# A change to a kernel

A Trainium2 kernel in Tile for eight cores. Each change is traced through the code before it is run; then its result is given, and at the end why.

## The inputs

From the reference program:

~~~python
kernel_name = 'mk_adaln_d1_jaxref_r8_0d9c51'
~~~

The reference program's inputs, by name, type and shape, before any split over the cores:

~~~text
L0_attn_x: bfloat16 [2, 1024, 256]
L0_attn_Wq: bfloat16 [256, 256]
L0_attn_bq: bfloat16 [256]
L0_attn_Wk: bfloat16 [256, 256]
L0_attn_bk: bfloat16 [256]
L0_attn_Wv: bfloat16 [256, 256]
L0_attn_bv: bfloat16 [256]
L0_attn_Wo: bfloat16 [256, 256]
L0_attn_bo: bfloat16 [256]
L0_ffn_gate_w: bfloat16 [32, 256]
L0_ffn_w1: bfloat16 [32, 256, 176]
L0_ffn_w2: bfloat16 [32, 176, 256]
L0_ffn_w3: bfloat16 [32, 256, 176]
L0_ffn_sw1: bfloat16 [256, 352]
L0_ffn_sw2: bfloat16 [352, 256]
L0_ffn_sw3: bfloat16 [256, 352]
L0_c: bfloat16 [2, 256]
L0_wmod: bfloat16 [256, 1536]
~~~

## The kernel

This version passes the check below. Parts that the changes do not touch are left out, as marked.

~~~python
import numpy as np
import concourse.bass as bass
import concourse.tile as tile
from concourse import mybir
import ml_dtypes
BF = mybir.dt.bfloat16
F32 = mybir.dt.float32
ACTF = mybir.ActivationFunctionType
ALU = mybir.AluOpType
AX = mybir.AxisListType
GROUPS = [list(range(8))]
NE = 32
NI = 176
CAP = 256.0
TINY = float(np.finfo(np.float32).tiny)
def input_shard_spec():
    ax = ("core_a", "core_b", "hbm")
    return {
        "L0_attn_x": (None, ax, None),
        "L0_attn_Wq": (None, ax),
        "L0_attn_Wk": (None, ax),
        "L0_attn_Wv": (None, ax),
        "L0_attn_bq": (ax,),
        "L0_attn_bk": (ax,),
        "L0_ffn_w1": (ax, None, None),
        "L0_ffn_w3": (ax, None, None),
    }
# ... lines 28 to 57 left out
    ident = np.eye(128, dtype=np.float32)
    neg = -30000.0
    mkk = np.tril(np.full((128, 128), neg, np.float32), -1)
# ... lines 61 to 69 left out
def kernel(tc, ins, outs):
# ... lines 71 to 80 left out
    with ExitStack() as st:
        sb = st.enter_context(tc.sbuf_pool(name="sb", bufs=1))
        wk = st.enter_context(tc.sbuf_pool(name="wk", bufs=2))
        ps = st.enter_context(tc.psum_pool(name="ps", bufs=1))
        BANK = 2048
        def scores_tile(name):
            return ps.tile([128, 1024], F32, name=name, tag="S", bufs=2, offset=0)
        def hidden_tile(name):
            return ps.tile([128, 1024], F32, name=name, tag="hh", bufs=3, offset=0)
        def bank(name, tag, k, bufs=1, dt=F32):
            return ps.tile([128, 512 if dt == F32 else 1024], dt, name=name, tag=tag, bufs=bufs, offset=k * BANK)
        def coll(dst, src, **kw):
            with tc.collective(replica_groups=GROUPS, shared_outs=[dst], sems=1) as cc:
                (r,) = cc.sems
                inc = cc.remote_dma_broadcast_einops(dst, src, remote_sem=r, **kw)
                cc.wait_inc(r, inc, acquire=[dst])
        wz = sb.tile([128, 512], BF, name="wz")
        nc.vector.memset(wz[:], 0.0)
        xo = sb.tile([128, 2, 256], BF, name="xo")
        nc.sync.dma_start(out=xo[:], in_=x.rearrange("b p d -> p b d"))
        c2 = sb.tile([2, 256], BF, name="c2")
        nc.scalar.dma_start(out=c2[:], in_=ins["L0_c"][:, :])
        mats = sb.tile([128, 6, 128], BF, name="mats")
        nc.sync.dma_start(out=mats[:], in_=mats_d[:, :, :])
        ident, mkk, ones, tri, sel, mkq = [mats[:, i, :] for i in range(6)]
        wmod = sb.tile([128, 2, 1536], BF, name="wmod")
        wmsrc = ins["L0_wmod"].rearrange("(j p) m -> p j m", p=128)
        nc.sync.dma_start(out=wmod[:, :, 0:512], in_=wmsrc[:, :, 0:512])
        auxl = sb.tile([128, 128], BF, name="auxl")
        nc.vector.memset(auxl[:], 0.0)
        brow = sb.tile([1, 2, 32], BF, name="brow")
        wqkv = sb.tile([128, 3, 2, 32], BF, name="wqkv")
# ... lines 113 to 116 left out
        w13m = sb.tile([128, 2, 4, 2, NI], BF, name="w13m")
        w13src = [ins["L0_ffn_" + n].rearrange("e (p j) i -> p e j i", j=2) for n in ["w1", "w3"]]
        pid = nc.sync.partition_id()
        auxr = sb.tile([128, 1024], BF, name="auxr")
        nc.vector.memset(auxr[:], 0.0)
        nc.sync.dma_start(out=auxr[0:7, :], in_=auxr_d[bass.ds(pid, 1), :, :].rearrange("g p t -> p (g t)"))
        wo = sb.tile([128, 2, 256], BF, name="wo")
        bvc = sb.tile([128, 2], BF, name="bvc")
        bor = sb.tile([1, 256], BF, name="bor")
        gw = sb.tile([32, 256], BF, name="gw")
        cwt = sb.tile([128, 2, 16], F32, name="cwt")
        negi = sb.tile([128, 32], F32, name="negi")
        def load_small(_):
            return [
                nc.sync.dma_start(out=w13m[:, 1], in_=w13src[1]),
                nc.sync.dma_start(out=wmod[:, :, 512:1536], in_=wmsrc[:, :, 512:1536]),
                nc.sync.dma_start(out=wo[:], in_=ins["L0_attn_Wo"].rearrange("(j p) m -> p j m", p=128)),
                nc.sync.dma_start(out=bvc[:], in_=ins["L0_attn_bv"].rearrange("(j p) -> p j", p=128)),
                nc.sync.dma_start(out=bor[:], in_=ins["L0_attn_bo"].rearrange("(o m) -> o m", o=1)),
                nc.sync.dma_start(out=gw[:], in_=ins["L0_ffn_gate_w"][:, :]),
                nc.sync.dma_start(out=cwt[:], in_=cw_d[bass.ds(pid, 1), :, :, :].rearrange("g p a k -> p (g a) k")),
                nc.sync.dma_start(out=negi[:], in_=negi_d[:, :]),
            ]
        w13 = [sb.tile([128, 4, 8, 352], BF, name="w13q%d" % q) for q in range(2)]
        w13o = [sb.tile([128, 4, 352], BF, name="w13o%d" % q) for q in range(2)]
        w2s = sb.tile([128, 47, 256], BF, name="w2s")
        sw13 = sb.tile([128, 2, 2, 352], BF, name="sw13")
        w2flat = ins["L0_ffn_w2"].rearrange("e i d -> (e i) d").rearrange("(p c) d -> p c d", c=44)
        def load_shared(_):
            return [nc.sync.dma_start(out=sw13[:, wi], in_=ins["L0_ffn_" + n].rearrange("(p j) i -> p j i", j=2))
                    for wi, n in enumerate(["sw1", "sw3"])] + [
                nc.sync.dma_start(out=w2s[:, 44:46, :], in_=ins["L0_ffn_sw2"][0:256, :].rearrange("(c p) d -> p c d", p=128)),
                nc.sync.dma_start(out=w2s[0:96, 46, :], in_=ins["L0_ffn_sw2"][256:352, :])]
        def load_w2(q):
            c = slice(0, 11) if q == 0 else slice(11, 44)
            return [nc.sync.dma_start(out=w2s[:, c, :], in_=w2flat[:, c, :])]
        def own_w13(q, wi, copy):
            for j in range(2):
                copy(out=w13o[q][:, 2 * wi + j, :].rearrange("p (e k c) -> p e k c", e=4, k=4),
                     in_=w13m[:, wi, :, j, :].rearrange("p e (k c) -> p e k c", k=4)[:, :, :, 22 * q:22 * q + 22])
        def send_w13(q, wi, n=1):
            coll(w13[q][:, 2 * wi:2 * wi + 2 * n], w13o[q][:, 2 * wi:2 * wi + 2 * n], repeat="R p a f -> S p a R f")
        mrk = sb.tile([1, 8], BF, name="mrk")
        def gated(slot, src, loads):
            m = nc.gpsimd.tensor_copy(out=mrk[:, slot:slot + 1], in_=src)
            for fn, i in loads:
                for d in fn(i):
                    tc.add_manual_dep(d.ins, m.ins.name, mybir.DependencyInfo(mybir.DependencyClass.Sync, mybir.DependencyReason.DATA), reason="weights behind the exchange")
        done = {}
        heap = []
        def start(t, gen):
            heap.append([t, len(heap), gen])
        def run():
            waiting = []
            now = 0.0
            while heap or waiting:
# ... lines 173 to 180 left out
                if isinstance(r, str):
                    if r in done:
                        heap.append([now, i, gen])
                    else:
                        waiting.append((r, i, gen))
                elif r is not None:
                    heap.append([now + r, i, gen])
                for w in [w for w in waiting if w[0] in done]:
                    waiting.remove(w)
                    heap.append([now, w[1], w[2]])
        def half(name, dt=F32, late=False):
            t = bank(name, "ml", 7) if late else bank(name, "m", 5, 3)
            return t[:] if dt == F32 else t[:].bitcast(dt)
        st.enter_context(tc.manual_schedule())
        junk = sb.tile([1, 8], F32, name="junk")
        nc.vector.memset(junk[:], 0.0)
        nc.scalar.activation(junk[:], junk[:], ACTF.Tanh)
        mhalf = sb.tile([128, 8], F32, name="mhalf")
        nc.vector.memset(mhalf[:], -0.5)
        wqp = sb.tile([128, 2, 128], BF, name="wqp")
        nc.vector.memset(wqp[:], 0.0)
        vau, kz = [], []
        for b in range(2):
            v = sb.tile([128, 8, 2, 17], BF, name="vau%d" % b)
            nc.vector.memset(v[:], 1.0)
            vau.append(v)
            kz.append(sb.tile([128, 2, 1024], BF, name="kz%d" % b))
        nc.gpsimd.memset(kz[0][:], 0.0)
        th = sb.tile([2, 256], F32, name="th")
# ... lines 210 to 212 left out
        sc = sb.tile([2, 256], BF, name="sc")
        def rstd(dst, var):
            nc.vector.tensor_scalar_add(out=dst, in0=var, scalar1=1e-5)
            nc.gpsimd.tensor_tensor(out=dst, in0=dst, in1=mhalf[:, 0:dst.shape[1]], op=ALU.pow)
        def warm(n):
            pw = half("pw")
            for i in range(n):
                nc.tensor.matmul(pw, lhsT=wz[:, 0:128], rhs=wz[:], start=True, stop=True)
        stt = sb.tile([128, 2, 6], F32, name="stt")
        mv = sb.tile([128, 2, 2], F32, name="mv")
        rs = sb.tile([128, 2], F32, name="rs")
# ... lines 224 to 227 left out
        rstd(rs[:], mv[:, :, 1])
        nc.gpsimd.memset(kz[1][:], 0.0)
        nc.vector.scalar_tensor_tensor(out=th[:], in0=th[:], scalar=1.0, in1=c2[:], op0=ALU.add, op1=ALU.mult)
        nc.vector.tensor_scalar_mul(out=sc[:], in0=th[:], scalar1=0.5)
        warm(7)
        ptp = half("ptp", BF)
        for j in range(2):
            nc.tensor.transpose(ptp[:, 4 * j:4 * j + 2], sc[:, j * 128:(j + 1) * 128], ident[0:2, 0:2])
        scT = sb.tile([128, 2, 2], BF, name="scT")
        nc.vector.tensor_copy(out=scT[:], in_=ptp[:, 0:8].rearrange("p (j k) -> p j k", j=2)[:, :, 0:2])
        xn = sb.tile([128, 2, 256], BF, name="xn")
        for b in range(2):
            nc.vector.tensor_scalar(out=xn[:, b, :], in0=xo[:, b, :], scalar1=mv[:, b, 0:1], scalar2=rs[:, b:b + 1], op0=ALU.subtract, op1=ALU.mult)
        pm1 = half("pm1")
        for k in range(4):
            for j in range(2):
                nc.tensor.matmul(pm1[:, 2 * k:2 * k + 2], lhsT=wmod[:, j, k * 128:(k + 1) * 128], rhs=scT[:, j, :], start=j == 0, stop=j == 1)
        sac = sb.tile([128, 2, 2], F32, name="sac")
        cac = sb.tile([128, 2, 2], F32, name="cac")
        pm1v = pm1[:, 0:8].rearrange("p (k j r) -> p k j r", k=2, j=2)
        nc.vector.tensor_copy(out=sac[:], in_=pm1v[:, 0])
        nc.vector.tensor_scalar_add(out=cac[:], in0=pm1v[:, 1], scalar1=1.0)
        scB = sb.tile([128, 2, 2, 128], BF, name="scB")
        for j in range(2):
            nc.gpsimd.tensor_copy(out=scB[:, j], in_=scT[:, j, :].unsqueeze(2).to_broadcast([128, 2, 128]))
        hTall = []
        for b in range(2):
            pt = half("pt", BF)
            hTo = sb.tile([128, 2, 128], BF, name="hTo%d" % b)
            for j in range(2):
                nc.tensor.transpose(pt[:, j * 128:(j + 1) * 128], xn[:, b, j * 128:(j + 1) * 128], ident)
            for j in range(2):
                if b == 0:
                    nc.vector.tensor_scalar(out=hTo[:, j, :], in0=pt[:, j * 128:(j + 1) * 128], scalar1=cac[:, j, b:b + 1], scalar2=sac[:, j, b:b + 1], op0=ALU.mult, op1=ALU.add)
                else:
                    nc.scalar.activation(hTo[:, j, :], pt[:, j * 128:(j + 1) * 128], ACTF.Identity, scale=cac[:, j, b:b + 1], bias=sac[:, j, b:b + 1])
            ha = sb.tile([128, 8, 256], BF, name="hTall%d" % b)
            hTall.append((ha, hTo))
        def gather_h(b):
            ha, hTo = hTall[b]
            coll(ha[:], hTo[:].rearrange("p j t -> p (j t)"), repeat="R p f -> S p R f")
# ... lines 269 to 279 left out
        auxt = sb.tile([128, 1024], BF, name="auxt")
        for hf in range(2):
            cs = slice(hf * 512, hf * 512 + 512)
            paux = scores_tile("paux")
            nc.tensor.matmul(paux[:, 0:512], lhsT=auxl[:, :], rhs=auxr[:, cs], start=True, stop=True)
            nc.scalar.copy(auxt[:, cs], paux[:, 0:512])
        gab = sb.tile([128, 2, 2, 256], F32, name="gab")
        sbc = sb.tile([128, 2, 2], F32, name="sbc")
        cbc = sb.tile([128, 2, 2], F32, name="cbc")
        gT = sb.tile([128, 2, 32], BF, name="gT")
        bvf = sb.tile([128, 2], F32, name="bvf")
        gs = sb.tile([128, 2, 256], F32, name="gs")
        g2 = sb.tile([128, 2, 256], F32, name="g2")
        def gains(gi, off):
            pg = half("pg", late=gi == 1)
            for b in range(2):
                for j in range(2):
                    nc.tensor.matmul(pg[:, b * 256:(b + 1) * 256], lhsT=scB[:, j, b], rhs=wmod[:, j, off:off + 256], start=j == 0, stop=j == 1)
            pgv = pg.rearrange("p (b d) -> p b d", b=2)
            if gi == 0:
                nc.vector.tensor_scalar_mul(out=g2[:], in0=pgv, scalar1=2.0)
                yield 1.0
            else:
                nc.scalar.activation(g2[:], pgv, ACTF.Copy, scale=2.0)
                yield "h2T1"
                yield 0.4
            nc.vector.tensor_scalar(out=gs[:], in0=g2[:], scalar1=0.0, scalar2=-0.5, op0=ALU.is_ge, op1=ALU.add)
            yield 1.0 + 0.6 * gi
            nc.vector.scalar_tensor_tensor(out=g2[:], in0=g2[:], scalar=-1.0, in1=g2[:], op0=ALU.mult, op1=ALU.max)
            yield 1.0 + 0.6 * gi
            nc.vector.scalar_tensor_tensor(out=gab[:, gi], in0=g2[:], scalar=0.5, in1=gs[:], op0=ALU.max, op1=ALU.mult)
            done["gains%d" % gi] = 1
        def mod2():
            yield from gains(0, 512)
        def mod2b():
            pm2 = half("pm2")
            for k, off in enumerate([768, 1024]):
                for jd in range(2):
                    for j in range(2):
                        nc.tensor.matmul(pm2[:, (2 * k + jd) * 2:(2 * k + jd) * 2 + 2],
                                         lhsT=wmod[:, j, off:off + 256].rearrange("p (q j) -> p j q", j=2)[:, jd, :],
                                         rhs=scT[:, j, :], start=j == 0, stop=j == 1)
            pm2v = pm2[:, 0:8].rearrange("p (k j r) -> p k j r", k=2, j=2)
            nc.vector.tensor_copy(out=sbc[:], in_=pm2v[:, 0])
            nc.vector.tensor_scalar_add(out=cbc[:], in0=pm2v[:, 1], scalar1=1.0)
            yield 0.8
            pgt = half("pgt", BF)
            for j in range(2):
                nc.tensor.transpose(pgt[:, j * 32:(j + 1) * 32], gw[:, :].rearrange("e (q j) -> e j q", j=2)[:, j, :], ident[0:32, 0:32])
            nc.vector.tensor_copy(out=gT[:], in_=pgt[:, 0:64].rearrange("p (j e) -> p j e", j=2))
            yield 0.8
            nc.vector.tensor_copy(out=bvf[:], in_=bvc[:])
            done["mod2"] = 1
        def mod3():
            yield "exp1"
            yield 0.05
            yield from gains(1, 1280)
        ENG = [mybir.EngineType.PE, mybir.EngineType.Activation, mybir.EngineType.DVE]
        qT = [sb.tile([128, 1024], BF, name="qk%d" % b) for b in range(2)]
        kT = kz
        sq = [sb.tile([128, 1024], BF, name="sq%d" % b) for b in range(2)]
        oks = [sb.tile([1, 1], mybir.dt.int32, name="ok%d" % b) for b in range(2)]
        def qkv(b):
            ha = hTall[b][0]
            pqks = []
            for hf in range(2):
                cs = slice(hf * 512, hf * 512 + 512)
                pqk = half("pqk")
                if b == 0:
                    nc.tensor.matmul(pqk, lhsT=auxl[:, :], rhs=auxr[:, cs], start=True, stop=False)
                for j in range(2):
                    nc.tensor.matmul(pqk.rearrange("p (r t) -> p r t", r=4), lhsT=wqp[:, j, :],
                                     rhs=ha[:, 4 * hf:4 * hf + 4, j * 128:(j + 1) * 128], start=b == 1 and j == 0, stop=j == 1)
                if b == 0:
                    nc.vector.tensor_copy(out=qT[b][:, cs], in_=pqk)
                    nc.scalar.copy(kT[b][0:32, 0, cs], pqk[64:96, :])
                    pqks.append(pqk)
                else:
                    nc.vector.tensor_tensor(out=qT[b][:, cs], in0=pqk, in1=auxt[:, cs], op=ALU.add)
                yield 0.7
            if b == 0:
                for hf in range(2):
                    cs = slice(hf * 512, hf * 512 + 512)
                    nc.vector.tensor_copy(out=kT[b][32:64, 1, cs], in_=pqks[hf][96:128, :])
            else:
                for h in range(2):
                    nc.gpsimd.tensor_copy(out=kT[b][32 * h:32 * h + 32, h, :], in_=qT[b][64 + 32 * h:96 + 32 * h, :])
            pv = half("pv")
            for t in range(8):
                for j in range(2):
                    nc.tensor.matmul(pv[:, t * 32:(t + 1) * 32], lhsT=ha[:, t, j * 128:(j + 1) * 128], rhs=wqkv[:, 2, j], start=j == 0, stop=j == 1)
            nc.vector.tensor_copy(out=vau[b][:, :, :, 0:16], in_=pv[:, 0:256].rearrange("p (t h r) -> p t h r", t=8, h=2))
            done["qkv%d" % b] = 1
        def scores_ok(b):
            yield "qkv%d" % b
            nc.vector.tensor_tensor(out=sq[b][:], in0=qT[b][:], in1=qT[b][:], op=ALU.mult)
            yield 1.2
            pn = half("pn")
            for t in range(8):
                nc.tensor.matmul(pn[:, t * 4:t * 4 + 4], lhsT=sq[b][:, t * 128:(t + 1) * 128], rhs=sel[:, 0:4], start=True, stop=True)
            mx = sb.tile([128, 2], BF, name="mx%d" % b)
            nc.vector.tensor_reduce(out=mx[:], in_=pn[:, 0:32].rearrange("p (t w h) -> p w t h", w=2, h=2), axis=AX.XY, op=ALU.max)
            yield 1.2
            for w in range(2):
                nc.tensor.matmul(pn[0:1, 128 + w * 128:256 + w * 128], lhsT=mx[:, w:w + 1], rhs=ident, start=True, stop=True)
            m1 = sb.tile([1, 2], F32, name="m1%d" % b)
            nc.vector.tensor_reduce(out=m1[:], in_=pn[0:1, 128:384].rearrange("p (w t) -> p w t", w=2), axis=AX.X, op=ALU.max)
            nc.vector.scalar_tensor_tensor(out=m1[:, 0:1], in0=m1[:, 0:1], scalar=1.0, in1=m1[:, 1:2], op0=ALU.mult, op1=ALU.mult)
            nc.vector.tensor_scalar(out=oks[b][:], in0=m1[:, 0:1], scalar1=57600.0, scalar2=None, op0=ALU.is_le)
            done["ok%d" % b] = 1
        def true_max(b, sp):
            mcol = wk.tile([128, 8, 128], BF, name="mcol", bufs=1)
            nc.vector.memset(mcol[:], 0.0)
            for h in range(2):
                for qi in range(8):
                    n = (qi + 1) * 128
                    mf = wk.tile([128, 2], F32, name="mf")
                    for c0 in range(0, n, 512):
                        w = min(512, n - c0)
                        nc.tensor.matmul(sp[:, 0:w], lhsT=qT[b][:, qi * 128:(qi + 1) * 128], rhs=kT[b][:, h, c0:c0 + w], start=True, stop=True)
                        if c0 + w == n:
                            nc.vector.tensor_tensor(out=sp[:, w - 128:w], in0=sp[:, w - 128:w], in1=mkq, op=ALU.add)
                        nc.vector.tensor_reduce(out=mf[:, c0 // 512:c0 // 512 + 1], in_=sp[:, 0:w], axis=AX.X, op=ALU.max)
                    if n > 512:
                        nc.vector.tensor_tensor(out=mf[:, 0:1], in0=mf[:, 0:1], in1=mf[:, 1:2], op=ALU.max)
                    c = 32 * h + 20
                    nc.vector.tensor_copy(out=mcol[:, qi, c:c + 1], in_=mf[:, 0:1])
                    nc.vector.tensor_tensor(out=mcol[:, qi, c + 1:c + 2], in0=mf[:, 0:1], in1=mcol[:, qi, c:c + 1], op=ALU.subtract)
            for hf in range(2):
                for t in range(4):
                    nc.tensor.matmul(sp[:, t * 128:(t + 1) * 128], lhsT=mcol[:, 4 * hf + t, :], rhs=ident, start=True, stop=True)
                hs = slice(hf * 512, hf * 512 + 512)
                nc.vector.tensor_tensor(out=qT[b][:, hs], in0=qT[b][:, hs], in1=sp[:, 0:512], op=ALU.subtract)
        def attend_true_max(b, ctx, pcs):
            sp = half("tm")
            true_max(b, sp)
            cx = wk.tile([64, 1024], BF, name="cx", bufs=1)
            nc.vector.memset(cx[:], 0.0)
            for c in range(2):
                for h in range(2):
                    for ki in range(4 * c + 4):
# ... lines 421 to 426 left out
                        p = wk.tile([128, 1024], BF, name="pTs", tag="pT%d" % (7 + ki % 2), bufs=1)
# ... lines 428 to 434 left out
            for h in range(2):
                rlf = wk.tile([128, 8], F32, name="rlf")
# ... lines 437 to 439 left out
        ctxs = [sb.tile([128, 8, 32], BF, name="ctx%d" % b) for b in range(2)]
        COMBOS = [[(0, 0)], [(0, 1), (0, 7)], [(0, 2), (0, 6)], [(0, 3), (0, 5)], [(0, 4), (1, 4)],
                  [(1, 0)], [(1, 1), (1, 7)], [(1, 2), (1, 6)], [(1, 3), (1, 5)]]
        VALUES = [[(0, 0)], [(0, 1), (0, 7)], [(0, 2), (0, 6)], [(0, 3), (0, 5)], [(0, 4)],
                  [(1, 0), (1, 4)], [(1, 1), (1, 7)], [(1, 2), (1, 6)], [(1, 3), (1, 5)]]
        def attend(b):
            q, ctx = qT[b], ctxs[b]
            yield "qkv%d" % b
            if b:
                yield "exp0"
                yield "ok1"
                okr = nc.values_load(oks[1][0:1, 0:1], engines=[mybir.EngineType.PE, mybir.EngineType.DVE])
                with tc.If(okr < 1):
                    true_max(1, half("tm"))
            pT = {}
            pcv = []
            def scores(ci):
                sp = scores_tile("sp")
                off = 0
                for h, ki in COMBOS[ci]:
                    n = 1024 - ki * 128
                    c0 = 0
                    while c0 < n:
                        w = min(n - c0, 512 - (off + c0) % 512)
                        first = c0 == 0
                        nc.tensor.matmul(sp[:, off + c0:off + c0 + w], lhsT=kT[b][:, h, ki * 128:(ki + 1) * 128],
                                         rhs=q[:, ki * 128 + c0:ki * 128 + c0 + w], start=True, stop=not first)
                        if first:
                            nc.tensor.matmul(sp[:, off:off + 128], lhsT=ident, rhs=mkk, start=False, stop=True)
                        c0 += w
                    off += n
                p = wk.tile([128, 1024], BF, name="pT%d" % ci, tag="pT%d" % ci, bufs=1)
                nc.scalar.activation(p[:, 0:off], sp[:, 0:off], ACTF.Exp, scale=0.25)
                off = 0
                for h, ki in COMBOS[ci]:
                    pT[(h, ki)] = p[:, off:off + 1024 - ki * 128]
                    off += 1024 - ki * 128
            left = [[ki + 1 for ki in range(8)] for _ in range(2)]
            def values(h, ki):
                for qi in range(ki, 8):
                    left[h][qi] -= 1
                    nc.tensor.matmul(pcv[h][:, qi, :], lhsT=pT[(h, ki)][:, (qi - ki) * 128:(qi - ki + 1) * 128],
                                     rhs=vau[b][:, ki, h, :], start=False, stop=not any(map(sum, left)))
            for ci in range(9):
                scores(ci)
                yield 0.95
                if ci == 2:
                    if b:
                        yield "ctx0"
                    pctx = bank("pctx", "pctx", 4)
                    pcv += [pctx[:, 136 * h:136 * h + 136].rearrange("p (t r) -> p t r", t=8) for h in range(2)]
                    nc.tensor.matmul(pctx[:, 0:272], lhsT=wz[:, 0:128], rhs=wz[:, 0:272], start=True, stop=False)
                if ci > 1:
                    for h, ki in VALUES[ci - 2]:
                        values(h, ki)
            done["exp%d" % b] = 1
            for ci in (7, 8):
                yield 0.1 if b else 0.95
                for h, ki in VALUES[ci]:
                    values(h, ki)
            pv4 = pctx[:, 0:272].rearrange("p (h t r) -> p t h r", h=2, t=8)
            rl = wk.tile([128, 8, 2], F32, name="rl")
            nc.vector.reciprocal(out=rl[:], in_=pv4[:, :, :, 16])
# ... lines 503 to 511 left out
        x1 = sb.tile([128, 2, 256], F32, name="x1")
        h2T = [sb.tile([128, 2, 128], BF, name="h2T%d" % b) for b in range(2)]
        wg = [sb.tile([128, 32], F32, name="wg%d" % b) for b in range(2)]
        wrep = [sb.tile([128, 128], BF, name="wrep%d" % b) for b in range(2)]
        cna = [sb.tile([128, 8, 32], BF, name="cna%d" % b) for b in range(2)]
        def mid(b):
            yield "ctx%d" % b
            cr = sb.tile([128, 8, 32], BF, name="cr%d" % b)
            coll(cr[:], ctxs[b][:], rearrange="R p S f -> S p R f")
            if b == 0:
                send_w13(1, 0, 2)
            else:
                done["cr1"] = 1
            yield 1.6 + 1.8 * b
            cT = sb.tile([128, 256], BF, name="cT%d" % b)
            pct = half("pct", BF, late=b == 1)
            for j in range(2):
                nc.tensor.transpose(pct[:, j * 128:(j + 1) * 128], cr[:, 4 * j:4 * j + 4, :].rearrange("p r f -> p (r f)"), ident)
            yield "mod2"
            for j in range(2):
                nc.vector.tensor_scalar_add(out=cT[:, j * 128:(j + 1) * 128], in0=pct[:, j * 128:(j + 1) * 128], scalar1=bvf[:, j:j + 1])
            yield 0.7 + 1.9 * b
            po = half("po", late=b == 1)
            nc.tensor.matmul(po[:, 0:256], lhsT=ones[0:1, :], rhs=bor[:, :], start=True, stop=False)
            for j in range(2):
                nc.tensor.matmul(po[:, 0:256], lhsT=cT[:, j * 128:(j + 1) * 128], rhs=wo[:, j, :], start=False, stop=j == 1)
            xx = x1[:, b, :]
            nc.vector.tensor_tensor(out=xx, in0=po[:, 0:256], in1=gab[:, 0, b, :], op=ALU.mult)
            nc.vector.tensor_tensor(out=xx, in0=xx, in1=xo[:, b, :], op=ALU.add)
            stt = sb.tile([128, 6], F32, name="sttb%d" % b)
            mv = sb.tile([128, 2], F32, name="mvb%d" % b)
            rs = sb.tile([128, 1], F32, name="rsb%d" % b)
# ... lines 544 to 548 left out
            xn2 = sb.tile([128, 2, 128], BF, name="xn2%d" % b)
            nc.vector.tensor_scalar(out=xn2[:].rearrange("p j q -> p q j"), in0=xx, scalar1=mv[:, 0:1], scalar2=rs[:], op0=ALU.subtract, op1=ALU.mult)
            yield 1.3 + 0.3 * b
            pt2 = half("pt2", BF, late=b == 1)
            for j in range(2):
                nc.tensor.transpose(pt2[:, j * 128:(j + 1) * 128], xn2[:, j, :], ident)
            for j in range(2):
                nc.vector.tensor_scalar(out=h2T[b][:, j, :], in0=pt2[:, j * 128:(j + 1) * 128],
                                        scalar1=cbc[:, j, b:b + 1], scalar2=sbc[:, j, b:b + 1], op0=ALU.mult, op1=ALU.add)
            done["h2T%d" % b] = 1
            yield 0.9 + 0.8 * b
            plg = half("plg", late=b == 1)
            for j in range(2):
                nc.tensor.matmul(plg[:, 0:32], lhsT=h2T[b][:, j, :], rhs=gT[:, j, :], start=j == 0, stop=j == 1)
            ew = sb.tile([128, 32], F32, name="ew%d" % b)
            mk = sb.tile([128, 32], BF, name="mk%d" % b)
            m8 = sb.tile([128, 8], F32, name="m8%d" % b)
            nm = sb.tile([128, 1], F32, name="nm%d" % b)
            ssum = sb.tile([128, 1], F32, name="ssum%d" % b)
            key = sb.tile([128, 32], F32, name="key%d" % b)
            nc.vector.tensor_reduce(out=nm[:], in_=plg[:, 0:32], axis=AX.X, op=ALU.max, negate=True)
            nc.scalar.activation(ew[:], plg[:, 0:32], ACTF.Exp, bias=nm[:], accum_out=ssum[:])
            done["ew%d" % b] = 1
# ... lines 572 to 576 left out
            nc.vector.max(out=m8[:], in_=key[:])
            nc.vector.tensor_scalar(out=mk[:], in0=key[:], scalar1=m8[:, 5:6], scalar2=None, op0=ALU.is_ge)
            yield 1.6
            pcn = half("pcn", late=b == 1)
            nc.tensor.matmul(pcn[:, 0:32], lhsT=ones, rhs=mk[:], start=True, stop=True)
            nc.tensor.matmul(pcn[:, 32:64], lhsT=tri, rhs=mk[:], start=True, stop=True)
            cnt = sb.tile([128, 32], BF, name="cnt%d" % b)
            bas = sb.tile([128, 32], F32, name="bas%d" % b)
            bas2 = sb.tile([128, 32], F32, name="basl%d" % b)
            nc.vector.tensor_copy(out=cnt[:], in_=pcn[:, 0:32])
            nc.vector.tensor_copy(out=bas2[:], in_=pcn[:, 32:64])
            coll(cna[b][:], cnt[:], repeat="R p f -> S p R f")
            done["cna%d" % b] = 1
            nc.vector.tensor_tensor(out=wg[b][:], in0=ew[:], in1=mk[:], op=ALU.mult)
            yield 1.3 + 0.3 * b
            tmpc = sb.tile([128, 32, 8 + 8 * b], F32, name="tmpc%d" % b)
# ... lines 593 to 599 left out
            wgb = sb.tile([128, 32, 4], BF, name="wgb%d" % b)
            nc.vector.scalar_tensor_tensor(out=wgb[:], in0=bas[:].unsqueeze(2).to_broadcast([128, 32, 4]), scalar=CAP, in1=wg[b][:].unsqueeze(2).to_broadcast([128, 32, 4]), op0=ALU.is_lt, op1=ALU.mult)
            yield 1.0 - 0.4 * b
            pwr = half("pwr", late=True)
            nc.tensor.matmul(pwr[:, 0:128], lhsT=wgb[:].rearrange("p e k -> p (e k)"), rhs=ident, start=True, stop=True)
            nc.vector.tensor_copy(out=wrep[b][:], in_=pwr[:, 0:128])
            done["wg%d" % b] = 1
        every = sb.tile([128, 2, 8, 256], BF, name="every")
        def experts(b):
            yield "h2T%d" % b
            yield "moe0" if b else "ctx1"
            if b == 0:
                yield "ew0"
            slots, hid = {}, {}
            st8 = {"n": 0}
            def lhs(wi, j, c):
                if c >= 44:
                    w = min(128, 352 - (c - 44) * 128)
                    return sw13[:, wi, j, (c - 44) * 128:(c - 44) * 128 + w], w
                return w13[c // 22][:, 2 * wi + j].rearrange("p r f -> p (r f)")[:, c % 22:2816:22], 128
            def chunks(g):
                return [44, 45, 46] if g == 0 else list(range(4 * g - 4, 4 * g))
            def l1(g):
                hh = hidden_tile("hh")
                for wi in range(2):
                    for i, c in enumerate(chunks(g)):
                        for j in range(2):
                            lw, w = lhs(wi, j, c)
                            nc.tensor.matmul(hh[0:w, wi * 512 + i * 128:wi * 512 + (i + 1) * 128], lhsT=lw, rhs=h2T[b][:, j, :], start=j == 0, stop=j == 1)
                sl = wk.tile([128, 512], BF, name="silu", bufs=3)
                if g == 0:
                    nc.scalar.activation(sl[:, 0:256], hh[:, 0:256], ACTF.Silu)
                    nc.scalar.activation(sl[0:96, 256:384], hh[0:96, 256:384], ACTF.Silu)
                else:
                    nc.scalar.activation(sl[:], hh[:, 0:512], ACTF.Silu)
                slots[g] = (hh, sl)
            def gate(g):
                hh, sl = slots.pop(g)
                hw = wk.tile([128, 512], BF, name="hw", bufs=12)
                hid[g] = hw
                if g == 0:
                    nc.vector.tensor_tensor(out=hw[:, 0:256], in0=hh[:, 512:768], in1=sl[:, 0:256], op=ALU.mult)
                    nc.vector.tensor_tensor(out=hw[0:96, 256:384], in0=hh[0:96, 768:896], in1=sl[0:96, 256:384], op=ALU.mult)
                else:
                    nc.vector.tensor_tensor(out=hw[:], in0=hh[:, 512:1024], in1=sl[:], op=ALU.mult)
            def route(g):
                hv = hid[g][:].rearrange("p (c t) -> p c t", c=4)
                eng = nc.vector if b else nc.gpsimd
                eng.tensor_tensor(out=hv, in0=hv, in1=wrep[b][:].unsqueeze(1).to_broadcast([128, 4, 128]), op=ALU.mult)
            def l2(g):
                hw = hid.pop(g)
                for i, c in enumerate(chunks(g)):
                    w = 96 if c == 46 else 128
                    nc.tensor.matmul(y[:, 0:256], lhsT=hw[0:w, i * 128:(i + 1) * 128], rhs=w2s[0:w, c, :], start=st8["n"] == 0, stop=st8["n"] == 46)
                    st8["n"] += 1
            LAG = 4 if b else 5
            y = None
            known = False
            routed = 1
            for n in range(12 + LAG):
                if n < 12:
                    l1(n)
                if n >= LAG and not known:
                    yield "wg%d" % b
                    known = True
# ... lines 665 to 671 left out
                if n > LAG:
                    if y is None:
                        yield "y0" if b else "ctx1"
                        y = bank("y", "y", 6)
                    l2(n - LAG - 1)
                if n == 11:
                    done["moe%d" % b] = 1
                yield 1.58 if LAG < n < 12 else 1.1 if n < 12 else 0.35
            l2(11)
            assert st8["n"] == 47
            yield "gains1"
            yo = wk.tile([128, 256], F32, name="yo")
            ob = wk.tile([128, 256], BF, name="ob")
# ... lines 685 to 688 left out
            ov = out[b].rearrange("(r p) d -> p r d", p=128)
            nc.sync.dma_start(out=ov[:, 0:4], in_=every[:, b, 0:4, :])
            (nc.scalar if b else nc.sync).dma_start(out=ov[:, 4:8], in_=every[:, b, 4:8, :])
        def w_first():
            yield "qkv0"
            for wi in range(2):
                own_w13(0, wi, nc.vector.tensor_copy)
            send_w13(0, 0, 2)
            gated(0, hTall[1][0][0:1, 0, 0:1], [(load_shared, 0), (load_w2, 0)])
            yield 7.0
            for wi in range(2):
                own_w13(1, wi, nc.gpsimd.tensor_copy)
            yield "cna0"
            gated(2, cna[0][0:1, 0, 0:1], [(load_w2, 1)])
        start(18.4, qkv(0))
        start(20.6, attend(0))
        start(18.0, w_first())
        start(22.4, scores_ok(0))
        start(23.8, qkv(1))
        start(22.4, scores_ok(1))
        start(25.0, attend(1))
        start(21.7, mod2())
        start(22.2, mod2b())
        start(33.5, mod3())
        start(28.0, mid(0))
        start(30.0, mid(1))
# ... lines 715 to 718 left out
~~~

## The check

Each version is built for the chip and then run in the instruction-level simulator with its race detector on. The run must end, and the outputs must be finite and agree with the reference within bounds. A version can fail by a data race, a semaphore race, a deadlock, NaN or inf, wrong values, a read of memory that it has not written, or a refusal by the build. The simulator fills memory that was never written with NaN and refuses most reads of bytes that still belong to an earlier tile. Tile gives a tile its slot at its first write; tiles of one tag take their slots in the order in which the code first writes them, while other ready work may be reordered; a deadlock over slots is found when the kernel is built.

## Change 1, to the kernel above

~~~diff
--- before.py
+++ after.py
@@ -83,10 +83,8 @@
         wk = st.enter_context(tc.sbuf_pool(name="wk", bufs=2))
         ps = st.enter_context(tc.psum_pool(name="ps", bufs=1))
         BANK = 2048
-        def scores_tile(name):
-            return ps.tile([128, 1024], F32, name=name, tag="S", bufs=2, offset=0)
-        def hidden_tile(name):
-            return ps.tile([128, 1024], F32, name=name, tag="hh", bufs=3, offset=0)
+        def big(name):
+            return ps.tile([128, 1024], F32, name=name, tag="S", bufs=3, offset=0)
         def bank(name, tag, k, bufs=1, dt=F32):
             return ps.tile([128, 512 if dt == F32 else 1024], dt, name=name, tag=tag, bufs=bufs, offset=k * BANK)
         def coll(dst, src, **kw):
@@ -142,14 +140,16 @@
         w2s = sb.tile([128, 47, 256], BF, name="w2s")
         sw13 = sb.tile([128, 2, 2, 352], BF, name="sw13")
         w2flat = ins["L0_ffn_w2"].rearrange("e i d -> (e i) d").rearrange("(p c) d -> p c d", c=44)
-        def load_shared(_):
+        def load_sw13(_):
             return [nc.sync.dma_start(out=sw13[:, wi], in_=ins["L0_ffn_" + n].rearrange("(p j) i -> p j i", j=2))
-                    for wi, n in enumerate(["sw1", "sw3"])] + [
+                    for wi, n in enumerate(["sw1", "sw3"])]
+        def load_sw2(_):
+            return [
                 nc.sync.dma_start(out=w2s[:, 44:46, :], in_=ins["L0_ffn_sw2"][0:256, :].rearrange("(c p) d -> p c d", p=128)),
                 nc.sync.dma_start(out=w2s[0:96, 46, :], in_=ins["L0_ffn_sw2"][256:352, :])]
         def load_w2(q):
-            c = slice(0, 11) if q == 0 else slice(11, 44)
-            return [nc.sync.dma_start(out=w2s[:, c, :], in_=w2flat[:, c, :])]
+            cs = [(0, 12)] if q == 0 else [(12, 28), (28, 44)]
+            return [nc.sync.dma_start(out=w2s[:, c0:c1, :], in_=w2flat[:, c0:c1, :]) for c0, c1 in cs]
         def own_w13(q, wi, copy):
             for j in range(2):
                 copy(out=w13o[q][:, 2 * wi + j, :].rearrange("p (e k c) -> p e k c", e=4, k=4),
@@ -188,9 +188,12 @@
                 for w in [w for w in waiting if w[0] in done]:
                     waiting.remove(w)
                     heap.append([now, w[1], w[2]])
-        def half(name, dt=F32, late=False):
-            t = bank(name, "ml", 7) if late else bank(name, "m", 5, 3)
+        def half(name, dt=F32):
+            t = bank(name, "m", 7)
             return t[:] if dt == F32 else t[:].bitcast(dt)
+        def front(name, dt=F32):
+            t = big(name)
+            return t[:, 0:512] if dt == F32 else t[:, 0:512].bitcast(dt)
         st.enter_context(tc.manual_schedule())
         junk = sb.tile([1, 8], F32, name="junk")
         nc.vector.memset(junk[:], 0.0)
@@ -215,7 +218,7 @@
             nc.vector.tensor_scalar_add(out=dst, in0=var, scalar1=1e-5)
             nc.gpsimd.tensor_tensor(out=dst, in0=dst, in1=mhalf[:, 0:dst.shape[1]], op=ALU.pow)
         def warm(n):
-            pw = half("pw")
+            pw = front("pw")
             for i in range(n):
                 nc.tensor.matmul(pw, lhsT=wz[:, 0:128], rhs=wz[:], start=True, stop=True)
         stt = sb.tile([128, 2, 6], F32, name="stt")
@@ -230,7 +233,7 @@
         nc.vector.scalar_tensor_tensor(out=th[:], in0=th[:], scalar=1.0, in1=c2[:], op0=ALU.add, op1=ALU.mult)
         nc.vector.tensor_scalar_mul(out=sc[:], in0=th[:], scalar1=0.5)
         warm(7)
-        ptp = half("ptp", BF)
+        ptp = front("ptp", BF)
         for j in range(2):
             nc.tensor.transpose(ptp[:, 4 * j:4 * j + 2], sc[:, j * 128:(j + 1) * 128], ident[0:2, 0:2])
         scT = sb.tile([128, 2, 2], BF, name="scT")
@@ -238,7 +241,7 @@
         xn = sb.tile([128, 2, 256], BF, name="xn")
         for b in range(2):
             nc.vector.tensor_scalar(out=xn[:, b, :], in0=xo[:, b, :], scalar1=mv[:, b, 0:1], scalar2=rs[:, b:b + 1], op0=ALU.subtract, op1=ALU.mult)
-        pm1 = half("pm1")
+        pm1 = front("pm1")
         for k in range(4):
             for j in range(2):
                 nc.tensor.matmul(pm1[:, 2 * k:2 * k + 2], lhsT=wmod[:, j, k * 128:(k + 1) * 128], rhs=scT[:, j, :], start=j == 0, stop=j == 1)
@@ -252,7 +255,7 @@
             nc.gpsimd.tensor_copy(out=scB[:, j], in_=scT[:, j, :].unsqueeze(2).to_broadcast([128, 2, 128]))
         hTall = []
         for b in range(2):
-            pt = half("pt", BF)
+            pt = front("pt", BF)
             hTo = sb.tile([128, 2, 128], BF, name="hTo%d" % b)
             for j in range(2):
                 nc.tensor.transpose(pt[:, j * 128:(j + 1) * 128], xn[:, b, j * 128:(j + 1) * 128], ident)
@@ -280,7 +283,7 @@
         auxt = sb.tile([128, 1024], BF, name="auxt")
         for hf in range(2):
             cs = slice(hf * 512, hf * 512 + 512)
-            paux = scores_tile("paux")
+            paux = big("paux")
             nc.tensor.matmul(paux[:, 0:512], lhsT=auxl[:, :], rhs=auxr[:, cs], start=True, stop=True)
             nc.scalar.copy(auxt[:, cs], paux[:, 0:512])
         gab = sb.tile([128, 2, 2, 256], F32, name="gab")
@@ -291,7 +294,7 @@
         gs = sb.tile([128, 2, 256], F32, name="gs")
         g2 = sb.tile([128, 2, 256], F32, name="g2")
         def gains(gi, off):
-            pg = half("pg", late=gi == 1)
+            pg = half("pg")
             for b in range(2):
                 for j in range(2):
                     nc.tensor.matmul(pg[:, b * 256:(b + 1) * 256], lhsT=scB[:, j, b], rhs=wmod[:, j, off:off + 256], start=j == 0, stop=j == 1)
@@ -344,7 +347,7 @@
             pqks = []
             for hf in range(2):
                 cs = slice(hf * 512, hf * 512 + 512)
-                pqk = half("pqk")
+                pqk = half("pqk") if b else front("pqk") if hf == 0 else bank("pqk", "pctx", 6)[:]
                 if b == 0:
                     nc.tensor.matmul(pqk, lhsT=auxl[:, :], rhs=auxr[:, cs], start=True, stop=False)
                 for j in range(2):
@@ -380,6 +383,7 @@
             mx = sb.tile([128, 2], BF, name="mx%d" % b)
             nc.vector.tensor_reduce(out=mx[:], in_=pn[:, 0:32].rearrange("p (t w h) -> p w t h", w=2, h=2), axis=AX.XY, op=ALU.max)
             yield 1.2
+            pn = half("pn")
             for w in range(2):
                 nc.tensor.matmul(pn[0:1, 128 + w * 128:256 + w * 128], lhsT=mx[:, w:w + 1], rhs=ident, start=True, stop=True)
             m1 = sb.tile([1, 2], F32, name="m1%d" % b)
@@ -442,36 +446,36 @@
                   [(1, 0)], [(1, 1), (1, 7)], [(1, 2), (1, 6)], [(1, 3), (1, 5)]]
         VALUES = [[(0, 0)], [(0, 1), (0, 7)], [(0, 2), (0, 6)], [(0, 3), (0, 5)], [(0, 4)],
                   [(1, 0), (1, 4)], [(1, 1), (1, 7)], [(1, 2), (1, 6)], [(1, 3), (1, 5)]]
+        zero_reg = nc.gpsimd.to_reg(0.0)
         def attend(b):
             q, ctx = qT[b], ctxs[b]
             yield "qkv%d" % b
             if b:
-                yield "exp0"
                 yield "ok1"
                 okr = nc.values_load(oks[1][0:1, 0:1], engines=[mybir.EngineType.PE, mybir.EngineType.DVE])
                 with tc.If(okr < 1):
                     true_max(1, half("tm"))
+                yield "exp0"
             pT = {}
             pcv = []
             def scores(ci):
-                sp = scores_tile("sp")
+                sp = big("sp")
                 off = 0
                 for h, ki in COMBOS[ci]:
                     n = 1024 - ki * 128
                     c0 = 0
                     while c0 < n:
                         w = min(n - c0, 512 - (off + c0) % 512)
-                        first = c0 == 0
                         nc.tensor.matmul(sp[:, off + c0:off + c0 + w], lhsT=kT[b][:, h, ki * 128:(ki + 1) * 128],
-                                         rhs=q[:, ki * 128 + c0:ki * 128 + c0 + w], start=True, stop=not first)
-                        if first:
-                            nc.tensor.matmul(sp[:, off:off + 128], lhsT=ident, rhs=mkk, start=False, stop=True)
+                                         rhs=q[:, ki * 128 + c0:ki * 128 + c0 + w], start=True, stop=True)
                         c0 += w
                     off += n
                 p = wk.tile([128, 1024], BF, name="pT%d" % ci, tag="pT%d" % ci, bufs=1)
                 nc.scalar.activation(p[:, 0:off], sp[:, 0:off], ACTF.Exp, scale=0.25)
                 off = 0
                 for h, ki in COMBOS[ci]:
+                    nc.gpsimd.affine_select(out=p[:, off:off + 128], in_=p[:, off:off + 128], pattern=[[1, 128]], compare_op=ALU.is_ge,
+                                            fill=zero_reg, base=0, channel_multiplier=-1)
                     pT[(h, ki)] = p[:, off:off + 1024 - ki * 128]
                     off += 1024 - ki * 128
             left = [[ki + 1 for ki in range(8)] for _ in range(2)]
@@ -482,19 +486,19 @@
                                      rhs=vau[b][:, ki, h, :], start=False, stop=not any(map(sum, left)))
             for ci in range(9):
                 scores(ci)
-                yield 0.95
-                if ci == 2:
+                yield 0.92
+                if ci == 3:
                     if b:
                         yield "ctx0"
-                    pctx = bank("pctx", "pctx", 4)
+                    pctx = bank("pctx", "pctx", 6)
                     pcv += [pctx[:, 136 * h:136 * h + 136].rearrange("p (t r) -> p t r", t=8) for h in range(2)]
                     nc.tensor.matmul(pctx[:, 0:272], lhsT=wz[:, 0:128], rhs=wz[:, 0:272], start=True, stop=False)
-                if ci > 1:
-                    for h, ki in VALUES[ci - 2]:
+                if ci > 2:
+                    for h, ki in VALUES[ci - 3]:
                         values(h, ki)
             done["exp%d" % b] = 1
-            for ci in (7, 8):
-                yield 0.1 if b else 0.95
+            for ci in (6, 7, 8):
+                yield 0.1 if b else 0.9
                 for h, ki in VALUES[ci]:
                     values(h, ki)
             pv4 = pctx[:, 0:272].rearrange("p (h t r) -> p t h r", h=2, t=8)
@@ -519,19 +523,21 @@
             cr = sb.tile([128, 8, 32], BF, name="cr%d" % b)
             coll(cr[:], ctxs[b][:], rearrange="R p S f -> S p R f")
             if b == 0:
+                gated(0, hTall[1][0][0:1, 0, 0:1], [(load_sw13, 0)])
                 send_w13(1, 0, 2)
+                gated(1, hTall[1][0][0:1, 0, 0:1], [(load_sw2, 0), (load_w2, 0)])
             else:
                 done["cr1"] = 1
             yield 1.6 + 1.8 * b
             cT = sb.tile([128, 256], BF, name="cT%d" % b)
-            pct = half("pct", BF, late=b == 1)
+            pct = half("pct", BF)
             for j in range(2):
                 nc.tensor.transpose(pct[:, j * 128:(j + 1) * 128], cr[:, 4 * j:4 * j + 4, :].rearrange("p r f -> p (r f)"), ident)
             yield "mod2"
             for j in range(2):
                 nc.vector.tensor_scalar_add(out=cT[:, j * 128:(j + 1) * 128], in0=pct[:, j * 128:(j + 1) * 128], scalar1=bvf[:, j:j + 1])
             yield 0.7 + 1.9 * b
-            po = half("po", late=b == 1)
+            po = half("po")
             nc.tensor.matmul(po[:, 0:256], lhsT=ones[0:1, :], rhs=bor[:, :], start=True, stop=False)
             for j in range(2):
                 nc.tensor.matmul(po[:, 0:256], lhsT=cT[:, j * 128:(j + 1) * 128], rhs=wo[:, j, :], start=False, stop=j == 1)
@@ -549,7 +555,7 @@
             xn2 = sb.tile([128, 2, 128], BF, name="xn2%d" % b)
             nc.vector.tensor_scalar(out=xn2[:].rearrange("p j q -> p q j"), in0=xx, scalar1=mv[:, 0:1], scalar2=rs[:], op0=ALU.subtract, op1=ALU.mult)
             yield 1.3 + 0.3 * b
-            pt2 = half("pt2", BF, late=b == 1)
+            pt2 = half("pt2", BF)
             for j in range(2):
                 nc.tensor.transpose(pt2[:, j * 128:(j + 1) * 128], xn2[:, j, :], ident)
             for j in range(2):
@@ -557,7 +563,7 @@
                                         scalar1=cbc[:, j, b:b + 1], scalar2=sbc[:, j, b:b + 1], op0=ALU.mult, op1=ALU.add)
             done["h2T%d" % b] = 1
             yield 0.9 + 0.8 * b
-            plg = half("plg", late=b == 1)
+            plg = half("plg")
             for j in range(2):
                 nc.tensor.matmul(plg[:, 0:32], lhsT=h2T[b][:, j, :], rhs=gT[:, j, :], start=j == 0, stop=j == 1)
             ew = sb.tile([128, 32], F32, name="ew%d" % b)
@@ -577,7 +583,7 @@
             nc.vector.max(out=m8[:], in_=key[:])
             nc.vector.tensor_scalar(out=mk[:], in0=key[:], scalar1=m8[:, 5:6], scalar2=None, op0=ALU.is_ge)
             yield 1.6
-            pcn = half("pcn", late=b == 1)
+            pcn = half("pcn")
             nc.tensor.matmul(pcn[:, 0:32], lhsT=ones, rhs=mk[:], start=True, stop=True)
             nc.tensor.matmul(pcn[:, 32:64], lhsT=tri, rhs=mk[:], start=True, stop=True)
             cnt = sb.tile([128, 32], BF, name="cnt%d" % b)
@@ -600,16 +606,15 @@
             wgb = sb.tile([128, 32, 4], BF, name="wgb%d" % b)
             nc.vector.scalar_tensor_tensor(out=wgb[:], in0=bas[:].unsqueeze(2).to_broadcast([128, 32, 4]), scalar=CAP, in1=wg[b][:].unsqueeze(2).to_broadcast([128, 32, 4]), op0=ALU.is_lt, op1=ALU.mult)
             yield 1.0 - 0.4 * b
-            pwr = half("pwr", late=True)
+            pwr = half("pwr")
             nc.tensor.matmul(pwr[:, 0:128], lhsT=wgb[:].rearrange("p e k -> p (e k)"), rhs=ident, start=True, stop=True)
             nc.vector.tensor_copy(out=wrep[b][:], in_=pwr[:, 0:128])
             done["wg%d" % b] = 1
         every = sb.tile([128, 2, 8, 256], BF, name="every")
         def experts(b):
             yield "h2T%d" % b
-            yield "moe0" if b else "ctx1"
-            if b == 0:
-                yield "ew0"
+            yield "moe0" if b else "ew0"
+            yield "exp1"
             slots, hid = {}, {}
             st8 = {"n": 0}
             def lhs(wi, j, c):
@@ -620,7 +625,7 @@
             def chunks(g):
                 return [44, 45, 46] if g == 0 else list(range(4 * g - 4, 4 * g))
             def l1(g):
-                hh = hidden_tile("hh")
+                hh = big("hh")
                 for wi in range(2):
                     for i, c in enumerate(chunks(g)):
                         for j in range(2):
@@ -644,7 +649,7 @@
                     nc.vector.tensor_tensor(out=hw[:], in0=hh[:, 512:1024], in1=sl[:], op=ALU.mult)
             def route(g):
                 hv = hid[g][:].rearrange("p (c t) -> p c t", c=4)
-                eng = nc.vector if b else nc.gpsimd
+                eng = nc.gpsimd if b == 0 and g % 2 else nc.vector
                 eng.tensor_tensor(out=hv, in0=hv, in1=wrep[b][:].unsqueeze(1).to_broadcast([128, 4, 128]), op=ALU.mult)
             def l2(g):
                 hw = hid.pop(g)
@@ -652,7 +657,7 @@
                     w = 96 if c == 46 else 128
                     nc.tensor.matmul(y[:, 0:256], lhsT=hw[0:w, i * 128:(i + 1) * 128], rhs=w2s[0:w, c, :], start=st8["n"] == 0, stop=st8["n"] == 46)
                     st8["n"] += 1
-            LAG = 4 if b else 5
+            LAG = 6 if b else 8
             y = None
             known = False
             routed = 1
@@ -672,11 +677,11 @@
                 if n > LAG:
                     if y is None:
                         yield "y0" if b else "ctx1"
-                        y = bank("y", "y", 6)
+                        y = bank("y", "pctx", 6)
                     l2(n - LAG - 1)
                 if n == 11:
                     done["moe%d" % b] = 1
-                yield 1.58 if LAG < n < 12 else 1.1 if n < 12 else 0.35
+                yield 1.58 if LAG < n < 12 else 1.1 if n < 12 else 0.6
             l2(11)
             assert st8["n"] == 47
             yield "gains1"
@@ -694,7 +699,6 @@
             for wi in range(2):
                 own_w13(0, wi, nc.vector.tensor_copy)
             send_w13(0, 0, 2)
-            gated(0, hTall[1][0][0:1, 0, 0:1], [(load_shared, 0), (load_w2, 0)])
             yield 7.0
             for wi in range(2):
                 own_w13(1, wi, nc.gpsimd.tensor_copy)
@@ -704,11 +708,11 @@
         start(20.6, attend(0))
         start(18.0, w_first())
         start(22.4, scores_ok(0))
-        start(23.8, qkv(1))
+        start(23.0, qkv(1))
         start(22.4, scores_ok(1))
         start(25.0, attend(1))
-        start(21.7, mod2())
-        start(22.2, mod2b())
+        start(29.5, mod2())
+        start(28.6, mod2b())
         start(33.5, mod3())
         start(28.0, mid(0))
         start(30.0, mid(1))
~~~

### Trace

1. The hunks, in order.
 - `big` replaces `scores_tile` and `hidden_tile`: tag "S", 3 slots of 4 KiB at offset 0.
 - `load_shared` splits into `load_sw13` and `load_sw2`; `load_w2` cuts at chunks 12, 28 and 44.
 - `half` becomes tag "m" at bank 7 with one slot; `front` takes the first bank of a `big` tile. The setup tiles and `paux` move there.
 - `pqk` of batch 0 uses an S slot, then tag "pctx" at bank 6.
 - `scores_ok` takes a second `pn`.
 - `attend`: the `If` precedes "exp0"; masking moves from a matmul to `affine_select`; values lag by 3; `pctx` moves to bank 6.
 - `mid`: two `gated` calls arrive, and `late` disappears.
 - `experts`: waits on "exp1", uses `big`, changes `route`'s engine, LAG 8 and 6, `y` on tag "pctx".
 - `w_first` loses one `gated`; start times change.

2. PSUM map. S holds 3 × 4096 bytes, so banks 0-1, 2-3 and 4-5. "pctx" is bank 6 and "m" is bank 7. Eight banks are covered and no two tags overlap. The earlier overlaps (hh over S, pctx and m over hh, y and ml over m) are gone.

3. One slot for "m": can a first write on TensorE precede, in program order, a remaining access of the old tile? That could be a slot cycle, so every `half` held across a yield matters.
 - `gains`: `pg` is last read into `g2`, before the first yield. `mod2b`: `pm2` is read before `yield 0.8`, `pgt` before the next.
 - `qkv(1)`: each `pqk` is read by the add before `yield 0.7`; `pv` has no yield inside.
 - `scores_ok`: the old `pn` spanned `yield 1.2`. Now `pn = half("pn")` follows that yield; columns 128:384 are written and read in the new tile, 0:32 only in the old one.
 - `po`, `pt2`, `pcn` and `pwr` show no yield between matmul and last read. `plg` shows its reads before `done["ew%d" % b]`; what follows there is left out.
 - `pct` is the exception: transposes, then `yield "mod2"`, then the reads.

4. Can `mod2b` take "m" during that wait? It starts at 28.6 and sets "mod2" after two 0.8 yields, near 30.2. `attend(0)` starts at 20.6: nine yields of 0.92 reach 28.88, three of 0.9 reach 31.58, and only then can "ctx0" follow. `mid(0)` adds 1.6 before `pct`, so that comes not before about 33.2. "mod2" is therefore already set, and the generator goes back on the heap at `now`. `run`'s picking line is left out, but an intervention needs another generator at that same instant using "m"; none is visible. `mid(1)` comes later still. This hold does not bite.

5. `gab[:, 0]` has no explicit wait in `mid`. `mod2` now starts at 29.5 and finishes after two 1.0 yields, at 31.5. The read in `mid(0)` comes after 33.2 + 0.7 = 33.9, so the writer is traced first. `gs` and `g2` are shared with `gains(1)`, which waits on "exp1", about 28.88 + 8.28 = 37.2.

6. S slots at the front. Batch 0's first `pqk` is held from 18.4 until the copies of `pqks` at 19.8. The next `big` is `scores(0)` at 20.6, so nothing is caught behind it. The second `pqk` in bank 6 also ends at 19.8; `pctx` of batch 0 is first written at ci 3. `front`'s bitcast covers one contiguous 2 KiB run per partition, the same 1024 bf16 as before.

7. Bank 6 in sequence: `pqk`, `pctx` 0, `pctx` 1, `y` 0, `y` 1. `pctx` 1 comes after `yield "ctx0"`, `y` 0 after "ctx1", `y` 1 after "y0". The `wz` matmul opens each `pctx` with `start=True` over all 272 columns, and values use `start=False`, so the accumulation rule of the Trainium skill's PSUM page is kept. Score segments now each use `start=True, stop=True`; they share banks but never accumulate, and clearing bits leaves data alone.

8. Mask direction. `sp` has keys on partitions and queries on columns, from `lhsT=kT`, `rhs=q`. The select keeps q − k ≥ 0. The old `mkk` was `np.tril(..., -1)`, negative where k > q, so the same triangle is removed. The diagonal block is the first 128 columns at `off`; for ci 1 that is 0 and 896. `p` is SBUF bf16, legal for GpSimd, and writes all 128 columns that `values` later reads. Could exp now overflow above the diagonal? The norm test bounds the q·k part of |score| by √57600 = 240, times 0.25 gives 60, finite in bf16. In the fallback, an infinity there would be replaced by the fill. `to_reg(0.0)` as a fill operand is not something the Trainium skill describes.

9. Values lag. ci 3 to 8 run VALUES 0 to 5, then 6, 7 and 8: all nine. VALUES[5] needs combos 5 and 4, both issued by then. `pT` tags have one slot: `attend(1)` writes pT6 at about 28.88 + 5.5, while batch 0 reads pT6 at 29.8, and likewise earlier for pT7 and pT8. No cycle.

10. The moved `If`: "ok1" follows about 24.4 + 2.4 = 26.8, with `sq[1]` and kz[1] already traced from the unmodified `qT[1]`. It uses bank 7 and the PE and DVE registers; the open `pctx` 0 sits in bank 6. `attend_true_max` takes one `half("tm")`; its inner lines are left out.

11. Experts. S is used only after "exp1", so all scores are traced. Three slots match the old hh count. `hw` has 12: at n = 11, `l2(2)` has run, leaving g 3 to 10. Batch 1's tile k needs batch 0's `l2(k)`; `l2(3)` comes at n = 12, 1.58 later, then one per 0.6, while batch 1 makes one per 1.1. The consumer stays ahead. `routed = 1` starts routing past g 0, whose tail is unwritten.

12. Weights. `l2(0)` reads 44-46 and `l2(1..3)` read 0-11; `load_sw2` and the `(0, 12)` slice are traced in `mid(0)`. `l2(4)` reads 12-15, loaded after "cna0"; `l2` waits for "wg0", which is later. sw13 is traced before "ew0". `own_w13(1)` at 26.8 precedes `send_w13(1, 0, 2)` after 31.58. `mrk` slots 0, 1 and 2 stay distinct.

13. Forecast: a pass. The riskiest access is `pct` in the single "m" slot across `yield "mod2"`, closed by `start(28.6, mod2b())` finishing before "ctx0". What remains open is the left-out lines in `mid` and `attend_true_max`, and the register fill.

Verdict before the run: it passes the check (chance of passing: 80 in 100).

### Result

The version produced NaN or inf.

~~~text
concourse.bass_interp.WorkerFailure: Worker process crashed during simulation: 1 (exit code 1)
Worker 1 raised bass_rust.NonfiniteError: dt.float32@sp_321_set:[[1024, 128], [1, 1024]]_acted has 4 nonfinite elements, 0.0030517578125%
~~~

## Trying a fix

The message names an fp32 view of an `sp` tile, 128 by 1024, on worker 1, with 4 nonfinite elements of 131072. Unwritten memory would likely give far more. The change dropped the `mkk` matmul, so `ACTF.Exp` sees raw scores above the diagonal; 0.25 times a score overflows fp32 beyond about 355. Step 8's bound of 240 does not cover this: it is on the q·k part only, without the position terms from `auxl` and `auxr`, and `true_max` subtracts a maximum over causal keys only, so a masked score may stand far above it. `affine_select` comes after the exponential. Which batch `sp_321` serves is not shown. A repair must bound the diagonal blocks before Exp; a minimum on VectorE there keeps the select and adds no PE mask.

~~~diff
--- before.py
+++ after.py
@@ -471,4 +471,8 @@
                         c0 += w
                     off += n
+                m0 = 0
+                for h, ki in COMBOS[ci]:
+                    nc.vector.tensor_scalar(out=sp[:, m0:m0 + 128], in0=sp[:, m0:m0 + 128], scalar1=320.0, scalar2=None, op0=ALU.min)
+                    m0 += 1024 - ki * 128
                 p = wk.tile([128, 1024], BF, name="pT%d" % ci, tag="pT%d" % ci, bufs=1)
                 nc.scalar.activation(p[:, 0:off], sp[:, 0:off], ACTF.Exp, scale=0.25)
~~~

Every masked element lies in a diagonal block, and 0.25 times 320 is 80, so its exponential is finite and the select then zeroes it. Causal scores accepted by the norm test stay near or below 240, and shifted ones near zero, so results keep their values. No tile or space is added; the new fp32 PSUM accesses are ordered with matmul and Exp. Left-out fallback lines, and a later fault hidden by this one, remain the risk. Chance of passing: 77 in 100.

The patched version passed the check.

The run confirms that bounding the diagonal blocks ahead of `ACTF.Exp` ends the refusal, though not which batch overflowed; the patched version was not run on a chip. It cures the infinity and keeps `affine_select`, but each batch gains 16 VectorE minimums that `Exp` waits for. Unaccepted causal scores of batch 0 above 320 in those blocks are clamped too, so they rest on left-out redo lines. The shifted causal scores that the try calls near zero lie at or below about zero, some perhaps far below, and the minimum leaves them alone. Adding `mkk` before `Exp` would also bound the entries.

## Why change 1 failed

The check lists NaN or inf without limiting that to outputs, and its message shows the simulator refusing a nonfinite activation result, even one that a later instruction overwrites. Before the change, the `ident`/`mkk` matmul added about -30000 to every future key, so `Exp` gave 0 there.

On a chip only the checker objects, as far as the code shows: `affine_select` puts the fill over those elements before `values` reads them.

The trace in hindsight. Step 8 reached the place and closed it wrongly. It asked "Could exp now overflow above the diagonal?" and answered with the norm test, which bounds only the q·k part of a score.

For a failed test it wrote that "an infinity there would be replaced by the fill". That is true of what `values` reads, but it left the activation's own result unexamined. The line `mkq` ahead of `tensor_reduce` in `true_max` was the other sign that the newly exposed entries had no bound.

Step 13 then left this out and ranked the `pct` slot as riskiest. Step 5 miscounts: `gains(0)` yields 1.0 three times before it writes `gab`, so `mod2` finishes at 32.5 and not at 31.5; that is still before the read, which comes after 33.9, so its conclusion stands. The slot plan, which the patched version keeps unchanged, was not the fault.

To carry over. When a change moves a causal mask from before exp to after it, check that the discarded scores are bounded on every path, including one shifted by a maximum over causal keys only. This simulator rejects an infinity at the activation even if a later select overwrites it.
